# A change to a kernel

A Trainium2 kernel in raw Bass for eight cores. Each change is traced through the code before it is run; then its result is given, and at the end why.

## The inputs

From the reference program:

~~~python
kernel_name = 'mk_seq_postln_d1_jaxref_2048_64ac91'
~~~

The reference program's inputs, by name, type and shape, before any split over the cores:

~~~text
L0_attn_x: float32 [1, 8192, 2048]
L0_attn_Wq: float32 [2048, 2048]
L0_attn_Wk: float32 [2048, 2048]
L0_attn_Wv: float32 [2048, 2048]
L0_attn_Wo: float32 [2048, 2048]
L0_attn_dog_params: float32 [32, 7]
L0_attn_sinks: float32 [32]
L0_ffn_weight: float32 [2048, 2048]
L0_ffn_lora_A: float32 [8, 16, 2048]
L0_ffn_lora_B: float32 [8, 2048, 16]
L0_ffn_router_w: float32 [8, 2048]
~~~

## The kernel

This version passes the check below. Parts that the changes do not touch are left out, as marked.

~~~python
import numpy as np
import contextlib
import concourse.bass as bass
import concourse.mybir as mybir
from concourse.bass_utils import run_bass_kernel_spmd
F32 = mybir.dt.float32
BF16 = mybir.dt.bfloat16
ALU = mybir.AluOpType
ACT = mybir.ActivationFunctionType
NCORES = 8
DM = 2048
TOWN = 1024
NPAIR = 16
NSTEP = 64
NI = 16
# ... lines 16 to 26 left out
    if hh == 0:
        return u % 2 == 1 and 8 <= u < 104
    return 4 <= u < 120
def by_array(m):
    return [(u, hh) for u in (2 * m, 2 * m + 1) for hh in range(2) if not by_dma(u, hh)]
def pv_steps():
    due, at = [], {}
    for m in range(NSTEP + 1):
        if due and m >= due[0][0]:
            at[m] = due.pop(0)[1:]
        if m < NSTEP:
            pr, n, j = split(m)
# ... lines 39 to 51 stand in the diff
            units.append(("v", pr // 2, 6))
        if pr < 15:
# ... lines 54 to 75 stand in the diff
NWO = len(WOUT)
for _g in range(8):
# ... lines 78 to 84 stand in the diff
COPY_V = {x: n + 1 for n, x in enumerate(x for x in ARRAY_TR if not (x[0] >= 120 and x[0] % 2))}
COPY_S = {x: n + 1 for n, x in enumerate(x for x in ARRAY_TR if x[0] >= 120 and x[0] % 2)}
FFN_ORDER = [(t, 0) for t in range(4)] + [(0, 1), (1, 1)]
FFN_ORDER += [(t, oc) for oc in range(1, 4) for t in range(4)][2:]
FFN_ORDER += [(4, 0), (4, 1)]
FFN_ORDER += [(t, oc) for t in range(4, 8) for oc in range(4)
              if (t, oc) not in ((4, 0), (4, 1), (7, 3))]
FFN_ORDER += [(7, 3), (7, 4)]
FFN_NO = {x: n + 1 for n, x in enumerate(FFN_ORDER)}
def build_program(nc):
    x_in = nc.dram_tensor("xt", [3 * 128, NI * 512], F32, kind="ExternalInput")
    xr_in = nc.dram_tensor("xr", [TOWN, DM], F32, kind="ExternalInput")
    wq_in = nc.dram_tensor("wq", [NPAIR * 128, NI * 128], F32, kind="ExternalInput")
    wk_in = nc.dram_tensor("wk", [NPAIR * 128, NI * 128], F32, kind="ExternalInput")
    wv_in = nc.dram_tensor("wv", [8 * 128, NI * 256], F32, kind="ExternalInput")
    wo_in = nc.dram_tensor("wo", [4 * 128, NI * 512], F32, kind="ExternalInput")
    wt_in = nc.dram_tensor("wt", [4 * 128, NI * 512], F32, kind="ExternalInput")
    ar_in = nc.dram_tensor("ar", [128, NI * 136], F32, kind="ExternalInput")
# ... lines 103 to 113 left out
    def take(n):
        off = top[0]
        top[0] += (n + 15) // 16 * 16
        assert top[0] <= NB, top[0]
        return off
    XT = [take(8192) for _ in range(3)]
    AT = take(16384)
    WO0 = take(8192)
    LATE0 = top[0]
    WK, WQ = [0, 0], [0, 0]
    WK[0], WQ[0] = take(2048), take(2048)
    WK[1], WQ[1] = take(2048), take(2048)
    WV = [take(4096) for _ in range(2)]
    LATE1 = top[0]
    KT = [take(1536) for _ in range(2)]
    QT = [take(1024) for _ in range(2)]
    VS = [take(3072) for _ in range(2)]
    PB = [[take(642) for _ in range(PBN[0])], [take(642) for _ in range(PBN[1])]]
    PT = [[take(2560) for _ in range(2)] for _ in range(2)]
    BI = [[take(2 * 640) for _ in range(2)] for _ in range(2)]
    TB = [[take(2 * 640) for _ in range(2)] for _ in range(2)]
    SX = [take(2 * 642) for _ in range(2)]
# ... lines 136 to 138 left out
    NSK = take(2 * 32)
    STA = [take(2 * 8) for _ in range(4)]
    LNS = [take(2 * 40) for _ in range(8)]
    DGP = SX[1]
    SETUP = PT[0][0]
    WO = [WO0] + XT
    R1 = [WV[0], WK[0], WV[1], WK[1]] + [LATE1 + 4096 * t for t in range(4)]
    WT = [LATE1 + 16384, WO0, XT[0], XT[1]]
# ... lines 147 to 152 left out
    assert LATE0 + 16384 <= LATE1 and RTS[1] + 128 <= LATE2
    def b(off, *dims, row=0, rows=128):
        return bass.AP(sb, row * NB + off, [[NB, rows]] + [list(d) for d in dims])
    def f(off, *dims, row=0, rows=128):
        return bass.AP(sf, row * NF + off // 2, [[NF, rows]] + [list(d) for d in dims])
    ctx = contextlib.ExitStack()
    psP = ctx.enter_context(nc.psum_tensor("psP", [128, 512], F32))
    psV = ctx.enter_context(nc.psum_tensor("psT", [128, 512], F32))
    psT = psV.bitcast(BF16)
    psS = [ctx.enter_context(nc.psum_tensor(f"psS{i}", [128, 1536], F32)) for i in range(2)]
    def p(t, off, *dims, row=0, rows=128):
        pitch = 1024 if t is psT else 1536 if t is psS[0] or t is psS[1] else 512
        return bass.AP(t, row * pitch + off, [[pitch, rows]] + [list(d) for d in dims])
    banks = [(psP, 0)] + [(psS[i // 3], 512 * (i % 3)) for i in range(6)]
    def bank(k, *dims, off=0):
        return p(banks[k][0], banks[k][1] + off, *dims)
# ... lines 169 to 175 stand in the diff
    d_bias = [[sem(f"d_bias{i}{h}") for h in range(2)] for i in range(2)]
    d_tr = [[[sem(f"d_tr{n}{h}{c}") for c in range(4)] for h in range(2)] for n in range(2)]
    d_wo = [[sem(f"d_wo{i}{q}") for q in range(4)] for i in range(4)]
    d_wt = [sem(f"d_wt{i}") for i in range(4)]
    d_ar, d_bt = sem("d_ar"), sem("d_bt")
    d_r = [sem(f"d_r{t}") for t in range(8)]
    d_yt = [sem(f"d_yt{t}") for t in range(8)]
    d_out = sem("d_out")
    s_proj, s_sc, s_tr, s_pv = sem("s_proj"), sem("s_sc"), sem("s_tr"), sem("s_pv")
    s_wo, s_rt, s_xt, s_ffn = sem("s_wo"), sem("s_rt"), sem("s_xt"), sem("s_ffn")
    s_par, s_flag, s_bm, s_rec, s_norm = (sem("s_par"), sem("s_flag"), sem("s_bm"),
                                          sem("s_rec"), sem("s_norm"))
    s_unv, s_add, s_stat, s_aggr, s_n1 = (sem("s_unv"), sem("s_add"), sem("s_stat"),
                                          sem("s_aggr"), sem("s_n1"))
    s_gate, s_scx, s_shift, s_n2v, s_huge = (sem("s_gate"), sem("s_scx"), sem("s_shift"),
                                             sem("s_n2v"), sem("s_huge"))
    s_parx, s_tab, s_sink, s_exp, s_ev = (sem("s_parx"), sem("s_tab"), sem("s_sink"),
                                          sem("s_exp"), sem("s_ev"))
    s_at, s_uns, s_log, s_rs, s_yb = (sem("s_at"), sem("s_uns"), sem("s_log"), sem("s_rs"),
                                      sem("s_yb"))
# ... lines 196 to 208 stand in the diff
        return d_wv[g % 2][q], 32 * (g // 2) + (16 if g % 2 == 0 else 32)
    def wo_at(oc, i):
        return d_wo[oc][i // 4], 64
    TR_DMA = {}
    for u in range(2 * NSTEP):
        for hh in range(2):
            if by_dma(u, hh):
                n, c = u // 4 % 2, u % 4
                TR_DMA[u, hh] = sum(1 for v in range(u % 8, u + 1, 8) if by_dma(v, hh)) * 16
    def tr_done(u, hh):
        if by_dma(u, hh):
            return d_tr[u // 4 % 2][hh][u % 4], TR_DMA[u, hh]
# ... lines 221 to 241 left out
    def tbank_before(m, done):
        for v, hh in reversed(by_array(m)[:done]):
            return (s_uns, COPY_S[v, hh]) if (v, hh) in COPY_S else (s_unv, COPY_V[v, hh])
        for k in range(m - 1, -1, -1):
            if k in PV_AT:
                return s_at, half(*PV_AT[k])
            for v, hh in reversed(by_array(k)):
                return (s_uns, COPY_S[v, hh]) if (v, hh) in COPY_S else (s_unv, COPY_V[v, hh])
        return None
    DST, TA, TU, GG = [SETUP + 2 * GW * k for k in range(4)]
    def col(k, n=1, step=1):
        return f(DGP + 2 * k, [step, n], rows=32)
    def row(off, c0=0, n=GW):
        return f(off + 2 * c0, [1, n], rows=32)
    z, mu = col(1, 2, 3), col(2, 2, 3)
    az, ez, dz, eq, lz, sp, ac, nb_, na1, ncc = (
        col(12, 2), col(14, 2), col(16, 2), col(18, 2), col(20, 2), col(22, 2), col(24, 2),
        col(26, 2), col(28), col(29))
    flg = f(CID + 8, [1, 1])
    def rest_add_no(t, oc):
        return NWO + FFN_NO[t, oc]
    WO_LAST = {t: max(WOUT["wo", t, oc, i0, i1] for oc in range(4) for i0, i1 in
                      ((0, 16), (15, 16)) if ("wo", t, oc, i0, i1) in WOUT) for t in range(8)}
    N1_ORDER = sorted(range(8), key=lambda t: WO_LAST[t])
    N1_NO = {t: n + 1 for n, t in enumerate(N1_ORDER)}
    WHOLE = [x for x in ORDER if x[0] == "wo" and x[4] == 16]
    STAT_NO = {x[1:3]: n + 1 for n, x in enumerate(WHOLE)}
    NSTAT = len(WHOLE)
    def tensor(t):
        held = {}
        free = dict.fromkeys(range(7))
        def need(at):
            if at is not None and held.get(at[0], 0) < at[1]:
                held[at[0]] = at[1]
                t.wait_ge(at[0], at[1])
        def project(unit, k):
            kind, a, c = unit[:3]
            if kind == "k":
# ... lines 280 to 286 stand in the diff
                                   b(XT[c] + i * 512, [1, 512]), start=(i == 0),
                                   stop=(i == NI - 1))
                    if i == NI - 1:
                        ins.then_inc(s_proj, 1)
                    yield 512
            elif kind == "q":
# ... lines 293 to 299 stand in the diff
                                   b(XT[c + 1] + i * 512, [1, 512]), start=(i == 0),
                                   stop=(i == NI - 1))
                    if i == NI - 1:
                        ins.then_inc(s_proj, 1)
                    yield 512
            elif kind == "v":
                for side in range(2):
                    blk, part = (c + side) // 4, (c + side) % 4
# ... lines 308 to 314 stand in the diff
                                       b(XT[blk] + i * 512 + part * 128, [1, 128]),
                                       b(WV[a % 2] + i * 256, [1, 256]), start=(i == 0),
                                       stop=(i == NI - 1))
                        if side == 1 and i == NI - 1:
                            ins.then_inc(s_proj, 1)
                        yield 256
            elif kind == "v1":
# ... lines 322 to 329 stand in the diff
                        ins.then_inc(s_proj, 1)
                    yield 256
            else:
                tt, oc, i0, i1 = unit[1:]
                for i in range(i0, i1):
                    if i % 4 == 0 or i == i0:
                        need(wo_at(oc, i))
                        need((s_at, half(min(i + 3, i1 - 1), tt // 4)))
                    if i == i0:
                        need(free[k])
                    ins = t.matmul(bank(k, [1, 512]), b(AT + i * 1024 + tt * 128, [1, 128]),
                                   b(WO[oc] + i * 512, [1, 512]), start=(i == i0),
                                   stop=(i == i1 - 1))
                    if i == i1 - 1:
                        ins.then_inc(s_wo, 1)
                    yield 512
                free[k] = (s_add, WOUT[unit])
                return
            free[k] = (s_ev, PROJ[unit])
        def run(live, cols=None):
            while live is not None and (cols is None or cols > 0):
                done = next(live, None)
                if done is None:
                    return
                if cols is not None:
                    cols -= done
        def in_turn(*lives):
# ... lines 357 to 366 stand in the diff
            need((s_ev, PROJ["k", pr, n + 1]))
            need((s_ev, PROJ["q", pr, n]))
            for which, base, c0, w in ((0, T0, 0, 384), (0, T0, 384, 256),
                                       (1, T1, 0, 256), (1, T1, 256, 384)):
                tile = n * 4 + 2 * j + which
                for hh in range(2):
                    need(free[1 + 3 * hh + (base + c0) // 512])
                    ins = t.matmul(
                        p(psS[hh], base + c0, [1, w]),
                        b(QT[pr % 2] + tile * 128, [1, 128], row=64 * hh, rows=64),
                        b(KT[pr % 2] + tile * 128 + c0, [1, w], row=64 * hh, rows=64),
                        start=True, stop=True, tile_position=(64 * hh, 0))
                    if which == 1:
                        ins.then_inc(s_sc, 1)
            for hh in range(2):
                free[1 + 3 * hh] = (s_bm, 4 * m + hh + 1)
                free[2 + 3 * hh] = free[3 + 3 * hh] = (s_bm, 4 * m + hh + 3)
        def transpose(m, turn):
            u, hh = by_array(m)[turn]
            t.wait_ge(s_norm, 2 * u + hh + 1)
            need(tbank_before(m, turn))
            for k in range(5):
                ins = t.transpose(p(psT, k * 128, [1, 128]),
                                  b(pslot(u, hh) + k * 128, [1, 128]), b(IDB, [1, 128]))
            ins.then_inc(s_tr, 1)
        def pv(pr, n, bank_free):
            g, u = pr // 2, pr * 8 + n * 4
            for c in range(4):
                for hh in range(2):
                    need(pt_done(u + c, hh))
            need(bank_free)
            for kb in (3, 4, 2, 5, 1, 6, 0, 7):
                c0, c1 = max(0, kb - 4), min(3, kb)
                need((s_ev, PROJ["v", g, n * 4 + kb]))
                for hh in range(2):
                    ins = t.matmul(
                        p(psV, c0 * 128, [1, (c1 - c0 + 1) * 128], row=64 * hh, rows=64),
                        b(VS[g % 2] + (n * 4 + kb) * 256 + ((2 * pr + hh) % 4) * 64, [1, 64]),
# ... lines 405 to 423 stand in the diff
            run(live)
# ... lines 425 to 431 stand in the diff
        spare = [2, 4, 5, 6, 1, 3, 0]
        for x in LATE[1:3]:
            k = spare.pop(0)
            run(project(x, k))
            spare.append(k)
        pv(15, 1, tbank_before(64, 0))
        for x in LATE[3:]:
            k = spare.pop(0)
            run(project(x, k))
            spare.append(k)
        for oc in range(4):
            for tt in range(4, 8):
                k = spare.pop(0)
                run(project(("wo", tt, oc, 0, 16), k))
                spare.append(k)
        def router(tt):
            k = spare.pop(0)
            need((d_ar, 16))
            need((d_yt[tt], 16))
            need(free[k])
            for i in range(NI):
                ins = t.matmul(bank(k, [1, 136]), b(AT + i * 1024 + tt * 128, [1, 128]),
                               b(ART + i * 136, [1, 136]), start=(i == 0), stop=(i == NI - 1))
            ins.then_inc(s_rt, 1)
            free[k] = (s_scx, tt + 1)
            spare.append(k)
        def low_transpose(tt):
            need((s_scx, tt + 1))
            need((s_se, tt) if tt else (s_at, 32))
            t.transpose(p(psT, 0, [1, 128]), b(SCX[tt % 4], [1, 128]),
                        b(IDB, [1, 128])).then_inc(s_xt, 1)
        def ffn(tt, oc, c0=0, w=512):
            k = spare.pop(0)
            need((d_wt[oc], 256))
            need((d_yt[tt], 16))
            need(free[k])
            for i in range(NI):
                t.matmul(bank(k, [1, w]), b(AT + i * 1024 + tt * 128, [1, 128]),
                         b(WT[oc] + i * 512 + c0, [1, w]), start=(i == 0), stop=False)
            return k
        def ffn_low(tt, oc, k, c0=0, w=512, slot=None):
            need((s_se, tt + 1))
            need((d_bt, 16))
            t.matmul(bank(k, [1, w]), b(SCT[tt], [1, 128]), b(BTT + oc * 512 + c0, [1, w]),
                     start=False, stop=True).then_inc(s_ffn, 1)
            free[k] = (s_add, rest_add_no(tt, oc if slot is None else slot))
            spare.append(k)
        for tt in range(4):
# ... lines 480 to 491 left out
        for x, k in zip(((2, 0), (3, 0), (0, 1), (1, 1)), on[2:]):
            ffn_low(*x, k)
        rest = [(tt, oc) for oc in range(1, 4) for tt in range(4)][2:]
        for idx, (tt, oc) in enumerate(rest):
# ... lines 496 to 498 left out
            if idx >= 8:
                low_transpose(idx - 4)
        for oc in range(2):
            k = ffn(4, oc)
            low_transpose(6 + oc)
            ffn_low(4, oc, k)
        for tt in range(4, 8):
            for oc in range(4):
                if (tt, oc) not in ((4, 0), (4, 1), (7, 3)):
                    ffn_low(tt, oc, ffn(tt, oc))
        ends = [ffn(7, 3, 0, 256), ffn(7, 3, 256, 256)]
# ... lines 510 to 517 stand in the diff
        v.tensor_tensor(az, az, z, ALU.min).then_inc(s_par, 1)
        v.wait_ge(s_parx, 1)
        v.tensor_scalar_add(dz, ez, 1.0).then_inc(s_par, 1)
        v.wait_ge(s_parx, 2)
        v.tensor_scalar_add(dz, dz, -1.0).then_inc(s_par, 1)
        v.wait_ge(s_par, 4)
        v.tensor_single_scalar(eq, dz, 0.0, ALU.is_equal).then_inc(s_par, 1)
        v.wait_ge(s_par, 5)
        v.tensor_tensor(dz, dz, eq, ALU.add).then_inc(s_par, 1)
        v.wait_ge(s_par, 6)
        v.tensor_tensor(lz, lz, eq, ALU.add).then_inc(s_par, 1)
        v.wait_ge(s_par, 7)
        v.reciprocal(dz, dz).then_inc(s_par, 1)
        v.wait_ge(s_par, 8)
        v.tensor_tensor(lz, lz, dz, ALU.mult).then_inc(s_par, 1)
        v.wait_ge(s_par, 9)
        v.tensor_tensor(lz, lz, ez, ALU.mult).then_inc(s_par, 1)
        v.wait_ge(s_par, 10)
        v.scalar_tensor_tensor(out=sp, in0=z, scalar=0.0, in1=lz, op0=ALU.max,
                               op1=ALU.add).then_inc(s_par, 1)
        v.wait_ge(s_par, 11)
        v.tensor_scalar_mul(sp, sp, SQ2).then_inc(s_par, 1)
        v.wait_ge(s_par, 12)
        v.reciprocal(ac, sp).then_inc(s_par, 1)
# ... lines 542 to 547 stand in the diff
        v.wait_ge(d_cid, 16)
        v.tensor_scalar(flg, f(CID, [1, 1]), 0.0, BIG, ALU.is_equal, ALU.mult).then_inc(s_flag, 1)
        v.wait_ge(s_parx, 4)
        v.wait_ge(s_par, 16)
        v.tensor_scalar(row(GG), row(TA), na1, ncc, ALU.mult, ALU.add).then_inc(s_par, 1)
        v.wait_ge(s_par, 17)
        v.wait_ge(s_parx, 6)
        v.scalar_tensor_tensor(out=row(GG), in0=row(TU), scalar=col(3), in1=row(GG),
                               op0=ALU.mult, op1=ALU.add).then_inc(s_par, 1)
        v.wait_ge(s_par, 18)
        v.memset(row(GG, 0, 128), BIG).then_inc(s_par, 1)
        v.wait_ge(s_par, 19)
        v.memset(row(GG, 640, GW - 640), BIG).then_inc(s_par, 1)
        def bias_min(u, hh):
# ... lines 562 to 571 left out
            v.tensor_tensor_reduce(
                out=f(SX[hh], [1, 640]), in0=p(psS[hh], T1 if c % 2 else T0, [1, 640]),
                in1=f(table, [1, 640]), scale=1.0, scalar=f(NSK + 2 * (2 * pr + hh), [1, 1]),
# ... lines 575 to 591 left out
        def wo_add(x, k):
            tt, oc, i0, i1 = x[1:]
            rc = R1[tt] + oc * 1024
            v.wait_ge(s_wo, WOUT[x])
            v.wait_ge(d_r[tt], 16)
            if i0:
                v.wait_ge(s_add, WOUT["wo", tt, oc, 0, i0])
            v.tensor_tensor(f(rc, [1, 512]), bank(k, [1, 512]), f(rc, [1, 512]),
                            ALU.add).then_inc(s_add, 1)
            if i1 == NI:
                v.wait_ge(s_add, WOUT[x])
                v.bn_stats(f(LNS[tt] + 12 * oc, [1, 6]), f(rc, [1, 512])).then_inc(s_stat, 1)
        for m in range(NSTEP):
            u = 2 * m
            turns = by_array(m)
            for w in (u, u + 1):
                for hh in range(2):
                    bias_min(w, hh)
            normalise(u)
            if len(turns) == 1:
                normalise(u + 1)
            for w, hh in turns:
                if w == u + 1 and hh == 0:
# ... lines 615 to 623 stand in the diff
            v.wait_ge(s_stat, no)
            v.bn_aggr(f(ls + 60, [1, 2]), f(ls, [1, 6 * slots])).then_inc(s_aggr, 1)
        def norm1(tt):
            ls, no = LNS[tt], N1_NO[tt]
            aggregate(tt, STAT_NO[tt, 3], 4)
            v.wait_ge(s_rs, no)
            v.tensor_scalar(f(R1[tt], [1, DM]), f(R1[tt], [1, DM]), f(ls + 60, [1, 1]),
                            f(ls + 64, [1, 1]), ALU.subtract, ALU.mult).then_inc(s_n1, 1)
        def huge():
            for k in range(2):
                v.memset(f(RTS[k] + 32, [1, 8]), HUGE).then_inc(s_huge, 1)
        spare = [2, 4, 5, 6, 1, 3, 0]
        wo_add(LATE[0], 0)
        rest = LATE[1:] + [("wo", tt, oc, 0, 16) for oc in range(4) for tt in range(4, 8)]
        for n, x in enumerate(rest):
            k = spare.pop(0)
            wo_add(x, k)
            spare.append(k)
            if n == 1:
                v.wait_ge(s_at, 32)
                huge()
            if x[2] == 3:
                norm1(x[1])
        def gate(tt):
            k = spare.pop(0)
            rs, g0 = RTS[tt % 2], 9 * tt
            lg, mx, rep, mr, ex, wd = (f(rs + 16 * j, [1, 8]) for j in range(6))
            nm, dn = f(rs + 96, [1, 1]), f(rs + 98, [1, 1])
            v.wait_ge(s_rt, tt + 1)
            if tt >= 2:
                v.wait_ge(s_scx, tt - 1)
            v.tensor_copy(lg, bank(k, [1, 8])).then_inc(s_gate, 1)
            v.wait_ge(s_gate, g0 + 1)
            v.max(out=mx, in_=lg).then_inc(s_gate, 1)
            v.wait_ge(s_gate, g0 + 2)
            if tt < 2:
                v.wait_ge(s_huge, tt + 1)
# ... lines 661 to 678 left out
            v.tensor_tensor(b(SCX[tt % 4], [16, 8], [1, 16]), bank(k, [16, 8], [1, 16], off=8),
                            f(rs + 80, [1, 8], [0, 16]), ALU.mult).then_inc(s_scx, 1)
            spare.append(k)
        def ffn_add(tt, oc, k, c0=0, w=512, slot=None):
            slot = oc if slot is None else slot
            rc = R1[tt] + oc * 1024 + 2 * c0
            no = FFN_NO[tt, slot]
            v.wait_ge(s_ffn, no)
            v.wait_ge(s_n1, N1_NO[tt])
            v.tensor_tensor(f(rc, [1, w]), bank(k, [1, w]), f(rc, [1, w]),
                            ALU.add).then_inc(s_add, 1)
            v.wait_ge(s_add, NWO + no)
            v.bn_stats(f(LNS[tt] + 12 * slot, [1, 6]), f(rc, [1, w])).then_inc(s_stat, 1)
        def norm2(tt):
            ls = LNS[tt]
            aggregate(tt, NSTAT + FFN_NO[tt, 4 if tt == 7 else 3], 5 if tt == 7 else 4)
# ... lines 695 to 702 left out
        for tt in range(4):
            gate(tt)
        on = [spare.pop(0) for _ in range(4)]
        ffn_add(0, 0, on[0])
        spare.append(on[0])
        on.append(spare.pop(0))
        ffn_add(1, 0, on[1])
        spare.append(on[1])
        on.append(spare.pop(0))
        for x, k in zip(((2, 0), (3, 0), (0, 1), (1, 1)), on[2:]):
# ... lines 713 to 715 left out
        for idx, (tt, oc) in enumerate(rest):
            k = spare.pop(0)
# ... lines 718 to 723 left out
        for tt in range(4, 8):
            for oc in range(4):
                if (tt, oc) != (7, 3):
                    k = spare.pop(0)
# ... lines 728 to 731 left out
        ends = [spare.pop(0), spare.pop(0)]
# ... lines 733 to 735 left out
    def scalar(s):
# ... lines 737 to 748 left out
        def evacuate(unit, k):
            kind, a, c = unit[:3]
            s.wait_ge(s_proj, PROJ[unit])
            if kind == "k":
                if a >= 2 and c == 0:
                    s.wait_ge(s_sc, 16 * (a - 1))
                s.activation(b(KT[a % 2] + c * 512, [1, 512]), bank(k, [1, 512]),
                             ACT.Copy).then_inc(s_ev, 1)
            elif kind == "q":
                if a >= 2 and c == 0:
                    s.wait_ge(s_sc, 16 * (a - 1))
                s.activation(b(QT[a % 2] + c * 512 + 127, [128, 4], [-1, 128]),
                             bank(k, [128, 4], [1, 128]), ACT.Copy,
                             scale=-SCALE).then_inc(s_ev, 1)
            elif kind == "v":
                if a >= 2 and c == 0:
                    s.wait_ge(s_pv, half(2 * a - 3, 1))
                s.activation(b(VS[a % 2] + c * 256, [1, 512]), bank(k, [1, 512]),
                             ACT.Copy).then_inc(s_ev, 1)
            else:
                s.activation(b(VS[0] + c * 256, [1, 256]), bank(k, [1, 256]),
                             ACT.Copy).then_inc(s_ev, 1)
# ... lines 771 to 776 left out
        def new_tables(pr, c):
            if pr:
                s.wait_ge(s_bm, 2 * (8 * pr - 6 + c) + 2)
            if c == 0:
                s.wait_ge(s_flag, 3)
# ... lines 782 to 789 left out
        def exponent(u, hh):
            pr, n, c = u // 8, u // 4 % 2, u % 4
            st = STA[u % 4]
            if n == 0 and c == 0:
                if u:
                    s.wait_ge(s_exp, 2 * u + hh - 1)
                s.activation(f(SX[hh] + 2 * 640, [1, 1]), f(NSK + 2 * (2 * pr + hh), [1, 1]),
# ... lines 797 to 800 left out
            if slot_before[u, hh] is not None:
                at, no = tr_done(slot_before[u, hh], hh)
                s.wait_ge(at, no)
            s.activation(b(pslot(u, hh), [1, 641]), f(SX[hh], [1, 641]), ACT.Exp,
                         bias=f(st + 4 * hh + 2, [1, 1]), scale=-1.0,
                         accum_out=f(st + 8 + 2 * hh, [1, 1])).then_inc(s_exp, 1)
        def unload(u, hh):
            pr, n, c = u // 8, u // 4 % 2, u % 4
            s.wait_ge(s_tr, TR_NO[u, hh])
            s.wait_ge(s_pv, half(pr - 1, n))
            s.activation(b(PT[n][hh] + c * 640, [1, 640]), p(psT, 0, [1, 640]),
                         ACT.Copy).then_inc(s_uns, 1)
        def keep_a(pr, n):
            s.wait_ge(s_pv, half(pr, n))
            s.activation(b(AT + pr * 1024 + n * 512, [1, 512]), p(psV, 0, [1, 512]),
# ... lines 816 to 832 stand in the diff
            if n == 1 and pr + 1 < NPAIR:
                new_tables(pr + 1, j)
            turns = by_array(m)
# ... lines 836 to 843 stand in the diff
        def scales(tt, no):
            ls = LNS[tt]
            s.wait_ge(s_aggr, no)
            if no == 1:
                s.wait_ge(s_flag, 2)
            s.activation(f(ls + 66, [1, 1]), f(ls + 62, [1, 1]), ACT.Ln,
                         bias=f(CID + 12, [1, 1])).then_inc(s_log, 1)
            s.wait_ge(s_log, no)
            s.activation(f(ls + 64, [1, 1]), f(ls + 66, [1, 1]), ACT.Exp,
                         scale=-0.5).then_inc(s_rs, 1)
        def y_cast(tt):
            s.wait_ge(s_n1, N1_NO[tt])
# ... lines 856 to 858 left out
        for tt in range(4):
            scales(tt, tt + 1)
        for tt in range(4):
            y_cast(tt)
        for tt in range(4, 8):
# ... lines 864 to 881 left out
        for tt in range(4):
            gate_exp(tt)
        for tt in range(4):
            low_unload(tt)
        rest = [(tt, oc) for oc in range(1, 4) for tt in range(4)][2:]
        for idx, (tt, oc) in enumerate(rest):
            if oc == 3:
                norm2(tt)
            if idx in (1, 3, 5, 7):
                gate_exp(4 + idx // 2)
            if idx >= 8:
                low_unload(idx - 4)
        low_unload(6)
        low_unload(7)
        for tt in range(4, 8):
            norm2(tt)
    def gpsimd(g):
        def load(dst, src, row0, cols, c0, width, done):
            g.dma_start(out=b(dst, [1, width]),
# ... lines 901 to 914 stand in the diff
        def load_wv(grp):
            if grp >= 2:
                g.wait_ge(s_proj, PROJ["v", grp - 2, 10])
            for q in range(8):
                load(WV[grp % 2] + 512 * q, wv_in, grp * 128, NI * 256, 512 * q, 512,
                     d_wv[grp % 2][q // 2])
        def load_wv0(q):
            load(WV[0] + 1024 * q, wv_in, 0, NI * 256, 1024 * q, 1024, d_wv[0][q])
        def load_wo(oc):
            for q in range(16):
                load(WO[oc] + 512 * q, wo_in, oc * 128, NI * 512, 512 * q, 512,
                     d_wo[oc][q // 4])
        def load_wt(oc):
            for q in range(16):
                load(WT[oc] + 512 * q, wt_in, oc * 128, NI * 512, 512 * q, 512, d_wt[oc])
        def load_r(tt):
# ... lines 931 to 938 stand in the diff
        g.wait_ge(s_fill, 1)
        g.affine_select(b(IDB, [1, 128]), b(IDB, [1, 128]), [[-1, 128]], ALU.is_equal, zero,
# ... lines 941 to 956 stand in the diff
            if n == 1 and j == 0:
                if pr + 2 < NPAIR:
                    load_wk(pr + 2)
                    load_wq(pr + 2)
                if pr == 14:
                    g.wait_ge(s_proj, max(PROJ["k", 14, 2], PROJ["q", 14, 1]))
                    load_r(1)
            if n == 0 and j == 1 and pr % 2 == 1:
                if pr // 2 + 2 < 8:
                    load_wv(pr // 2 + 2)
                if pr == 13:
                    g.wait_ge(s_proj, PROJ["v", 6, 10])
                    load_r(0)
                    for u in (99, 101, 103):
                        at, no = tr_done(u, 0)
                        g.wait_ge(at, no)
                    load_wo(0)
        for u in (118, 119):
            at, no = tr_done(u, 1)
            g.wait_ge(at, no)
        g.wait_ge(s_proj, max(PROJ["k", 15, 0], PROJ["v", 7, 10]))
        load_r(2)
        load_wo(1)
        g.wait_ge(s_proj, max(PROJ["k", 15, 2], PROJ["q", 15, 1]))
        load_r(3)
        load_wo(2)
        load_wo(3)
        g.wait_ge(s_at, 32)
        load_wt(0)
        load(ART, ar_in, 0, NI * 136, 0, NI * 136, d_ar)
        load(BTT, bt_in, 0, DM, 0, DM, d_bt)
        for oc in range(3):
            g.wait_ge(s_wo, WOUT["wo", 7, oc, 0, 16])
# ... lines 990 to 995 stand in the diff
        y.dma_start(out=bass.AP(g_dram, 0, [[GW, 32], [1, GW]]), in_=row(GG)).then_inc(d_g, 16)
        def load_bias(pr):
            if pr >= 2:
                y.wait_ge(s_bm, 2 * (8 * pr - 9) + 2)
            for hh in range(2):
                y.dma_start(out=f(BI[pr % 2][hh], [1, 640]),
                            in_=bass.AP(g_dram, (2 * pr + hh) * GW, [[1, 128], [1, 640]])
                            ).then_inc(d_bias[pr % 2][hh], 16)
        def transpose(u, hh):
            pr, n, c = u // 8, u // 4 % 2, u % 4
            y.wait_ge(s_norm, 2 * u + hh + 1)
            if pr and c == 0:
                y.wait_ge(s_pv, half(pr - 1, n))
            y.dma_start_transpose(out=b(PT[n][hh] + c * 640, [128, 5], [1, 128]),
# ... lines 1010 to 1020 stand in the diff
                    if by_dma(u, hh):
                        transpose(u, hh)
            if n == 1 and j == 1 and pr + 2 < NPAIR:
                load_bias(pr + 2)
        y.wait_ge(s_at, 32)
        for tt in range(4, 8):
            y.dma_start(out=f(R1[tt], [1, DM]),
                        in_=bass.AP(xr_in, tt * 128 * DM, [[DM, 128], [1, DM]])
                        ).then_inc(d_r[tt], 16)
        def store(tt, c0, c1):
            y.dma_start(out=bass.AP(y_out, tt * 128 * DM + c0, [[DM, 128], [1, c1 - c0]]),
                        in_=f(R1[tt] + 2 * c0, [1, c1 - c0])).then_inc(d_out, 16)
        for tt in range(8):
# ... lines 1034 to 1036 left out
        for tt in range(7):
# ... lines 1038 to 1056 left out
def kernel(L0_attn_x, L0_attn_Wq, L0_attn_Wk, L0_attn_Wv, L0_attn_Wo,
# ... lines 1058 to 1061 left out
    def cols(w, width):
        w = np.asarray(w, dtype=f32)
        n = w.shape[1] // width
        return np.ascontiguousarray(
            w.reshape(NI, 128, n, width).transpose(2, 1, 0, 3).reshape(n * 128, NI * width))
# ... lines 1067 to 1069 left out
    wo = cols(L0_attn_Wo, 512)
# ... lines 1071 to 1086 left out
    for c in range(NCORES):
# ... lines 1088 to 1090 left out
        xt = xs.reshape(3, 512, NI, 128).transpose(0, 3, 2, 1).reshape(3 * 128, NI * 512)
        in_maps.append({
            "xt": np.ascontiguousarray(xt), "xr": flip(own),
            "wq": wq, "wk": wk, "wv": wv, "wo": wo, "wt": wt, "ar": ar, "bt": bt,
            "dog": dog, "snk": snk, "cid": np.full((128, 4), float(c), f32),
        })
    res = run_bass_kernel_spmd(nc, in_maps, core_ids=list(range(NCORES)))
    y = np.concatenate([flip(r["y"]) for r in res.results], axis=0)
    return y.reshape(1, 8192, DM)
~~~

## The check

Each version is built for the chip and then run in the instruction-level simulator with its race detector on. The run must end, and the outputs must be finite and agree with the reference within bounds. A version can fail by a data race, a semaphore race, a deadlock, NaN or inf, wrong values, a read of memory that it has not written, or a refusal by the build. The simulator fills memory that was never written with NaN and refuses most reads of bytes that still belong to an earlier tile. The race detector takes semaphore waits and drains, with what follows from them, as order. Queue order serves between TensorE's matmuls and transposes, except in the row-tile case below; on another engine it does not order a compute instruction's write after an earlier compute instruction's read, whatever the distance. It also counts as data races, when nothing orders them, two engines on one PSUM bank and 32-partition quadrant, reads included; two matmuls from different row tiles of one tiling mode into one bank and quadrant; and two Pool instructions in which different Q7 cores both read or both write the same 16 partitions, the cores being counted from each operand's start partition. A wait on an engine's compute instruction covers its earlier compute instructions. Most reads of SBUF or PSUM bytes last written under another tensor's name are refused, padding included.

## Change 1, to the kernel above

~~~diff
--- before.py
+++ after.py
@@ -39,13 +39,14 @@
             if j == 1:
                 due.append((m + (2 if by_dma(2 * m, 1) else 1), pr, n))
     return at
+OPEN_BANK = (6, 0, 1, 2, 3, 4)
 PV_AT = pv_steps()
 PV_STEP = {half: m for m, half in PV_AT.items()}
 def dense_plan():
     opening = [("k", 0, 0), ("k", 1, 0)] + [("v1", 0, t) for t in range(4)]
-    opening += [("q", 0, 0), ("k", 0, 1), ("k", 1, 1)]
-    units = [("v", 0, 4), ("v", 0, 6), ("k", 0, 2), ("q", 0, 1), ("q", 1, 0),
-             ("v", 0, 8), ("v", 0, 10)]
+    opening += [("k", 0, 1), ("k", 1, 1)] + [("v1", 0, t) for t in range(4, 8)]
+    opening += [("q", 0, 0)]
+    units = [("q", 1, 0), ("k", 0, 2), ("v", 0, 8), ("v", 0, 10)]
     for pr in range(1, NPAIR):
         units += [("k", pr, 2), ("q", pr, 1)]
         if pr % 2 == 0:
@@ -54,22 +55,21 @@
             units += [("k", pr + 1, 0), ("k", pr + 1, 1), ("q", pr + 1, 0)]
             tiles = (8, 10) if pr % 2 == 0 else (0, 2, 4)
             units += [("v", pr // 2 + pr % 2, t) for t in tiles]
-    begun = [(0, 0), (1, 0), (2, 0), (3, 0), (0, 1)]
+    begun = [(t, oc) for oc in range(2) for t in range(4)][:126 - len(units)]
+    full = [(t, oc) for oc in range(4) for t in range(4) if (t, oc) not in begun]
     units += [("wo", t, oc, 0, 15) for t, oc in begun]
-    late = [("wo", t, oc, 0, 16) for t, oc in ((1, 1), (2, 1), (3, 1), (0, 2), (1, 2))]
+    late = [("wo", t, oc, 0, 16) for t, oc in full[:5]]
     late += [("wo", t, oc, 15, 16) for t, oc in begun]
-    late += [("wo", t, oc, 0, 16) for t, oc in ((2, 2), (3, 2), (0, 3), (1, 3), (2, 3), (3, 3))]
+    late += [("wo", t, oc, 0, 16) for t, oc in full[5:]]
+    units += late
     first, second = {}, {}
     for m in range(NSTEP):
-        if m == 63:
-            units += late
-        first[m] = units.pop(0) if units else None
-        second[m] = units.pop(0) if units else None
+        first[m], second[m] = units.pop(0), units.pop(0)
     return opening, first, second, units
 OPENING, FIRST, SECOND, LATE = dense_plan()
 ORDER = list(OPENING)
 for _m in range(NSTEP):
-    ORDER += [x for x in (FIRST[_m], SECOND[_m]) if x]
+    ORDER += [FIRST[_m], SECOND[_m]] + ([("q", 0, 1)] if _m == 0 else [])
 ORDER += LATE + [("wo", t, oc, 0, 16) for oc in range(4) for t in range(4, 8)]
 PROJ = {x: n + 1 for n, x in enumerate(x for x in ORDER if x[0] != "wo")}
 WOUT = {x: n + 1 for n, x in enumerate(x for x in ORDER if x[0] == "wo")}
@@ -78,7 +78,7 @@
     for _t in range(0, 12, 2):
         if ("v", _g, _t) in PROJ:
             PROJ["v", _g, _t + 1] = PROJ["v", _g, _t]
-for _t in range(4):
+for _t in range(8):
     PROJ["v", 0, _t] = PROJ["v1", 0, _t]
 ARRAY_TR = [x for m in range(NSTEP) for x in by_array(m)]
 TR_NO = {x: n + 1 for n, x in enumerate(ARRAY_TR)}
@@ -169,7 +169,7 @@
     def sem(name):
         return ctx.enter_context(nc.semaphore(name))
     d_dog, d_cid, d_snk, d_g = sem("d_dog"), sem("d_cid"), sem("d_snk"), sem("d_g")
-    d_x = [[sem(f"d_x{i}{q}") for q in range(4)] for i in range(3)]
+    d_x = [[sem(f"d_x{i}{q}") for q in range(8)] for i in range(3)]
     d_wk = [[sem(f"d_wk{i}{q}") for q in range(4)] for i in range(2)]
     d_wq = [[sem(f"d_wq{i}{q}") for q in range(4)] for i in range(2)]
     d_wv = [[sem(f"d_wv{i}{q}") for q in range(4)] for i in range(2)]
@@ -196,13 +196,9 @@
     s_gex, s_se, s_n2s = sem("s_gex"), sem("s_se"), sem("s_n2s")
     s_fill = sem("s_fill")
     def wk_at(pr, q):
-        if pr < 2:
-            return d_wk[pr][0], 16
-        return d_wk[pr % 2][q], 16 * (pr // 2 + (q == 0))
+        return d_wk[pr % 2][q], 16 * (pr // 2 + 1)
     def wq_at(pr, q):
-        if pr < 2:
-            return d_wq[pr][0], 16
-        return d_wq[pr % 2][q], 16 * (pr // 2 + (q == 0))
+        return d_wq[pr % 2][q], 16 * (pr // 2 + 1)
     def wv_at(g, q):
         if g == 0:
             return d_wv[0][q], 16
@@ -280,7 +276,8 @@
                 for i in range(NI):
                     if i % 4 == 0:
                         need(wk_at(a, i // 4))
-                        need((d_x[c][i // 4], 16))
+                    if i % 2 == 0:
+                        need((d_x[c][i // 2], 16))
                     if i == 0:
                         need(free[k])
                     ins = t.matmul(bank(k, [1, 512]), b(WK[a % 2] + i * 128, [1, 128]),
@@ -293,7 +290,8 @@
                 for i in range(NI):
                     if i % 4 == 0:
                         need(wq_at(a, i // 4))
-                        need((d_x[c + 1][i // 4], 16))
+                    if i % 2 == 0:
+                        need((d_x[c + 1][i // 2], 16))
                     if i == 0:
                         need(free[k])
                     ins = t.matmul(bank(k, [1, 512]), b(WQ[a % 2] + i * 128, [1, 128]),
@@ -308,7 +306,8 @@
                     for i in range(NI):
                         if i % 4 == 0:
                             need(wv_at(a, i // 4))
-                            need((d_x[blk][i // 4], 16))
+                        if i % 2 == 0:
+                            need((d_x[blk][i // 2], 16))
                         if i == 0:
                             need(free[k])
                         ins = t.matmul(bank(k, [1, 256], off=256 * side),
@@ -322,8 +321,12 @@
                 for i in range(NI):
                     if i % 4 == 0:
                         need(wv_at(0, i // 4))
-                        need((d_x[0][i // 4], 16))
-                    ins = t.matmul(bank(k, [1, 256]), b(XT[0] + i * 512 + c * 128, [1, 128]),
+                    if i % 2 == 0:
+                        need((d_x[c // 4][i // 2], 16))
+                    if i == 0:
+                        need(free[k])
+                    ins = t.matmul(bank(k, [1, 256]),
+                                   b(XT[c // 4] + i * 512 + c % 4 * 128, [1, 128]),
                                    b(WV[0] + i * 256, [1, 256]), start=(i == 0),
                                    stop=(i == NI - 1))
                     if i == NI - 1:
@@ -357,10 +360,12 @@
             lives = list(lives)
             while lives:
                 for live in list(lives):
-                    for _ in range(4):
-                        if next(live, None) is None:
+                    for _ in range(2):
+                        done = next(live, None)
+                        if done is None:
                             lives.remove(live)
                             break
+                        yield done
         def scores(m):
             pr, n, j = split(m)
             need((s_ev, PROJ["k", pr, n]))
@@ -405,19 +410,22 @@
                         b(PT[n][hh] + c0 * 640 + (kb - c0) * 128, [512, c1 - c0 + 1], [1, 128]),
                         start=(kb == 3), stop=(kb == 7), tile_position=(0, 64 * hh))
             ins.then_inc(s_pv, 1)
-        in_turn(project(OPENING[0], 0), project(OPENING[1], 1),
-                *(project(OPENING[2 + k], 2 + k) for k in range(4)))
-        in_turn(project(OPENING[6], 5), project(OPENING[7], 6), project(OPENING[8], 0))
+        run(in_turn(*(project(OPENING[k], k) for k in range(6))))
+        run(in_turn(*(project(OPENING[6 + k], OPEN_BANK[k]) for k in range(6))))
+        run(project(OPENING[12], 5))
         t.wait_ge(s_fill, 2)
         live = project(FIRST[0], 0)
         for m in range(NSTEP):
             scores(m)
             run(live)
-            live = project(SECOND[m], 1 if m in PV_AT else 3) if SECOND[m] else None
+            live = project(SECOND[m], 1 if m in PV_AT or m == 0 else 3)
+            size = 8192
+            if m == 0:
+                live, size = in_turn(live, project(("q", 0, 1), 3)), 16384
             turns = by_array(m)
             share = {1: (0.5,), 2: (0.36, 0.33), 4: (0.25, 0.2, 0.25, 0.2)}[len(turns)]
             for turn in range(len(turns)):
-                run(live, 8192 * share[turn])
+                run(live, size * share[turn])
                 if turn == len(turns) - 1 and m not in PV_AT:
                     run(live)
                 transpose(m, turn)
@@ -425,7 +433,7 @@
             if m in PV_AT:
                 pv(*PV_AT[m], tbank_before(m, len(turns)))
             after = FIRST[m + 1] if m + 1 < NSTEP else LATE[0]
-            live = project(after, 0) if after else None
+            live = project(after, 0)
             if m not in PV_AT:
                 run(live, 1536)
         run(live)
@@ -510,8 +518,6 @@
         ffn_low(7, 3, ends[0], 0, 256, 3)
         ffn_low(7, 3, ends[1], 256, 256, 4)
     def vector(v):
-        v.wait_ge(d_snk, 16)
-        v.tensor_scalar_mul(f(NSK, [1, 32]), f(NSK, [1, 32]), -1.0).then_inc(s_flag, 1)
         v.wait_ge(d_dog, 16)
         v.tensor_scalar_mul(az, z, -1.0).then_inc(s_par, 1)
         v.wait_ge(s_par, 1)
@@ -542,6 +548,8 @@
         v.wait_ge(s_par, 13)
         v.scalar_tensor_tensor(out=nb_, in0=mu, scalar=-1.0, in1=ac, op0=ALU.mult,
                                op1=ALU.mult).then_inc(s_par, 1)
+        v.wait_ge(d_snk, 16)
+        v.tensor_scalar_mul(f(NSK, [1, 32]), f(NSK, [1, 32]), -1.0).then_inc(s_flag, 1)
         v.memset(f(CID + 12, [1, 1]), EPS).then_inc(s_flag, 1)
         v.tensor_scalar_mul(na1, col(0), -1.0).then_inc(s_par, 1)
         v.tensor_scalar_mul(ncc, col(6), -1.0).then_inc(s_par, 1)
@@ -615,9 +623,9 @@
                     normalise(w)
                 if (w, hh) in COPY_V:
                     unload(w, hh)
-            if FIRST[m] and FIRST[m][0] == "wo":
+            if FIRST[m][0] == "wo":
                 wo_add(FIRST[m], 0)
-            if SECOND[m] and SECOND[m][0] == "wo":
+            if SECOND[m][0] == "wo":
                 wo_add(SECOND[m], 1 if m in PV_AT else 3)
         def aggregate(tt, no, slots):
             ls = LNS[tt]
@@ -816,17 +824,18 @@
                          ACT.Copy).then_inc(s_at, 1)
         for k in range(6):
             evacuate(OPENING[k], k)
+        for k in range(6):
+            evacuate(OPENING[6 + k], OPEN_BANK[k])
+        evacuate(OPENING[12], 5)
         new_tables(0, 0)
         new_tables(0, 1)
-        for x, k in zip(OPENING[6:], (5, 6, 0)):
-            evacuate(x, k)
         for m in range(NSTEP):
             pr, n, j = split(m)
             u = 2 * m
             for w in (u, u + 1):
                 for hh in range(2):
                     exponent(w, hh)
-            if FIRST[m] and FIRST[m][0] != "wo":
+            if FIRST[m][0] != "wo":
                 evacuate(FIRST[m], 0)
             if n == 0 and j == 0:
                 next_tables(pr)
@@ -836,8 +845,10 @@
             for turn, (w, hh) in enumerate(turns):
                 if (w, hh) in COPY_S:
                     unload(w, hh)
-            if SECOND[m] and SECOND[m][0] != "wo":
-                evacuate(SECOND[m], 1 if m in PV_AT else 3)
+            if SECOND[m][0] != "wo":
+                evacuate(SECOND[m], 1 if m in PV_AT or m == 0 else 3)
+            if m == 0:
+                evacuate(("q", 0, 1), 3)
             if m in PV_AT:
                 keep_a(*PV_AT[m])
         keep_a(15, 1)
@@ -901,14 +912,17 @@
                         in_=bass.AP(src, row0 * cols + c0, [[cols, 128], [1, width]])
                         ).then_inc(done, 16)
         def load_x(blk, q):
-            load(XT[blk] + q * 2048, x_in, blk * 128, NI * 512, q * 2048, 2048, d_x[blk][q])
+            load(XT[blk] + q * 1024, x_in, blk * 128, NI * 512, q * 1024, 1024, d_x[blk][q])
+        def load_wk_piece(pr, q):
+            load(WK[pr % 2] + 512 * q, wk_in, pr * 128, NI * 128, 512 * q, 512, d_wk[pr % 2][q])
         def load_wk(pr):
-            g.wait_ge(s_proj, PROJ["k", pr - 2, 2])
+            if pr >= 2:
+                g.wait_ge(s_proj, PROJ["k", pr - 2, 2])
             for q in range(4):
-                load(WK[pr % 2] + 512 * q, wk_in, pr * 128, NI * 128, 512 * q, 512,
-                     d_wk[pr % 2][q])
+                load_wk_piece(pr, q)
         def load_wq(pr):
-            g.wait_ge(s_proj, PROJ["q", pr - 2, 1])
+            if pr >= 2:
+                g.wait_ge(s_proj, PROJ["q", pr - 2, 1])
             for q in range(4):
                 load(WQ[pr % 2] + 512 * q, wq_in, pr * 128, NI * 128, 512 * q, 512,
                      d_wq[pr % 2][q])
@@ -931,8 +945,11 @@
             g.dma_start(out=f(R1[tt], [1, DM]),
                         in_=bass.AP(xr_in, tt * 128 * DM, [[DM, 128], [1, DM]])
                         ).then_inc(d_r[tt], 16)
-        load(WK[0], wk_in, 0, NI * 128, 0, 2048, d_wk[0][0])
+        load_wk_piece(0, 0)
         load_x(0, 0)
+        load_wk_piece(1, 0)
+        load_wv0(0)
+        load_x(0, 1)
         zero = g.alloc_register("fillzero")
         g.reg_mov(zero, 0.0)
         g.memset(b(IDB, [1, 128]), 1.0).then_inc(s_fill, 1)
@@ -941,16 +958,18 @@
                         base=0, channel_multiplier=1).then_inc(s_fill, 1)
         g.iota(f(DST, [1, GW], rows=32), [[-1, GW]], base=639, channel_multiplier=0,
                allow_small_or_imprecise_dtypes=True).then_inc(s_fill, 1)
-        load(WK[1], wk_in, 128, NI * 128, 0, 2048, d_wk[1][0])
-        load_wv0(0)
         for q in range(1, 4):
-            load_x(0, q)
+            load_wk_piece(0, q)
+            load_wk_piece(1, q)
+            load_x(0, 2 * q)
             load_wv0(q)
-        load(WQ[0], wq_in, 0, NI * 128, 0, 2048, d_wq[0][0])
-        for blk in (1, 2):
-            for q in range(4):
-                load_x(blk, q)
-        load(WQ[1], wq_in, 128, NI * 128, 0, 2048, d_wq[1][0])
+            load_x(0, 2 * q + 1)
+        for q in range(8):
+            load_x(1, q)
+        load_wq(0)
+        load_wq(1)
+        for q in range(8):
+            load_x(2, q)
         load_wv(1)
         for m in range(NSTEP):
             pr, n, j = split(m)
@@ -990,6 +1009,7 @@
             load_wt(oc + 1)
     def sync(y):
         y.dma_start(out=f(DGP, [1, 8], rows=32), in_=dog_in.ap()).then_inc(d_dog, 16)
+        y.wait_ge(d_x[0][1], 16)
         y.dma_start(out=f(CID, [1, 4]), in_=cid_in.ap()).then_inc(d_cid, 16)
         y.dma_start(out=f(NSK, [1, 32]), in_=snk_in.ap()).then_inc(d_snk, 16)
         y.wait_ge(s_par, 20)
@@ -1010,11 +1030,12 @@
                                   in_=b(pslot(u, hh), [1, 640])
                                   ).then_inc(d_tr[n][hh][c], 16)
         y.wait_ge(d_g, 16)
+        y.wait_ge(d_x[1][7], 16)
         load_bias(0)
         for m in range(NSTEP):
             pr, n, j = split(m)
             if m == 0:
-                y.wait_ge(d_x[2][3], 16)
+                y.wait_ge(d_x[2][7], 16)
                 load_bias(1)
             for u in (2 * m, 2 * m + 1):
                 for hh in range(2):
~~~

### Trace

1. Hunks in order.
 - Plan: adds `OPEN_BANK`; reorders `OPENING` (13 units, eight `v1`); cuts `units`; `begun` and `full` are now computed; `late` joins `units`; ("q",0,1) is placed in `ORDER` after m=0.
 - `PROJ["v",0,t]` aliases for t<8.
 - `d_x` 4→8 semaphores per block; `wk_at`/`wq_at` per quarter.
 - Tensor projections wait `d_x[..][i // 2]`; `v1` takes `XT[c // 4]` and `need(free[k])`.
 - `in_turn` becomes a yielding generator; the opening runs as 6+6+1; m=0 interleaves SECOND[0] (bank 1) and ("q",0,1) (bank 3).
 - Vector: the NSK negation moves later; None tests go.
 - Scalar: evacuation follows the new opening.
 - Gpsimd: `load_x` in eighths, weight quarters, new load order.
 - Sync: waits on `d_x` before CID/NSK and before the bias loads.

2. Semaphore budget and values. `d_x` grows from 12 to 24; the printed names come to about 148 in all, below the 256 on the core that the Trainium skill's overview page gives, of which some are reserved. `wk_at(0,q)` asks 16 and `load_wk_piece(0,q)` gives one 16; for pr=2 it asks 32 after a second piece that waited `PROJ["k",0,2]`. `wq_at` follows the same count. Each `d_x[blk][q]` gets one DMA of 1024 columns, which is i=2q and 2q+1 at 512 each, so `i // 2` matches. This closes.

3. Opening trip. The first `in_turn` gives two matmuls per unit per round. In round 8 the units issue their 16th matmul in list order, so `s_proj` counts 1..6 match `PROJ`. The 17th `next` sets `free[k]`. The second batch uses banks 6,0,1,2,3,4: bank 6 has no holder, bank 0 waits `s_ev` for ("k",0,0), banks 1 to 4 wait for k10 and v1 0 to 2. ("q",0,0) on bank 5 waits for v1 3. Scalar evacuates `OPENING[6 + k], OPEN_BANK[k]`, then `OPENING[12], 5`: same banks, same order. Closed.

4. m=0. FIRST[0]=("q",1,0) on bank 0. SECOND[0]=("k",0,2) on bank 1 and ("q",0,1) on bank 3 interleave by two; k finishes before q, matching `ORDER`. The size 16384 is 32 × 512. There are four turns at m=0, and the last `run(live)` drains the pair, since m=0 is not in `PV_AT`. `scores(2)` needs k02 and q01, both evacuated at the end of scalar's m=0. Banks 1 and 3 are gated by `free`, set from `s_bm`. Closed.

5. Could setup hang or lose an order? Sync waits `d_x[0][1]`, issued by gpsimd before its memset with no wait in front. Vector waits `d_dog` first, later `d_snk`, then `d_cid`; all arrive. `s_flag` still goes 1 (NSK), 2 (EPS), 3 (flag) on one engine. The GG store still precedes the bias loads through `d_g`. No cycle.

6. Late plan by count. Initial units 4; pr 1..15 give 30 (k2, q1); even pr gives 7 ("v",.,6); pr<15 gives 14×3=42 and tiles 7×2+7×3=35. Total 118. So `[:126 - len(units)]` is `[:8]`: `begun` = (0..3,0),(0..3,1). `full` = (0,2),(1,2),(2,2),(3,2),(0,3),(1,3),(2,3),(3,3). In all 118+8+16=142; 128 are popped, 14 remain as LATE. At m=63 the units are (0,2) and (1,2).
 LATE: [0] (2,2), [1] (3,2), [2] (0,3), [3..10] the eight pieces with i0=15, in order (0,0)..(3,0),(0,1)..(3,1), [11..13] (1,3),(2,3),(3,3).

7. Are the loads early enough for the begun units? (2,0) is at m=60 and needs `d_r[2]`, which waits the hh=1 transposes of u=118 and 119 at m=59, and v 7,10 at m=57. (3,0) needs `load_r(3)`, gated by units of m=58. WO[1] is needed at m=61 under the same gates. No gate lies later than its consumer, so there is no deadlock there.

8. The order inside LATE is the next question: does anything assume that oc 3 comes last for its row? Vector says `if x[2] == 3:` then `norm1(x[1])`. In `rest`, n=0 is (3,2) and n=1 is ("wo",0,3,0,16). So `norm1(0)` is called at n=1. The units ("wo",0,0,15,16) and ("wo",0,1,15,16) are LATE[3] and LATE[7], which are later in vector's own program.

9. What has written LNS[0] by then? `wo_add` writes `LNS[tt] + 12 * oc` only under `if i1 == NI:`. The begun pieces have i1=15, so they add into R1 but make no statistics. By n=1 row 0 has had oc 2 (m=63) and oc 3: slots 2 and 3. Slots 0 and 1, floats 0 to 11, have none. `aggregate(0, STAT_NO[0, 3], 4)` waits `s_stat` for 5: the whole units so far are (0,2),(1,2),(2,2),(3,2),(0,3), so the wait is met. Then `bn_aggr(..., f(ls, [1, 6 * slots]))` reads 24 floats, 12 of them never written by any printed instruction. LNS has its own `take(2 * 40)`, and no printed alias covers it. In the older plan `late[:5]` ended at (1,2), so every 15..16 piece preceded oc 3.

10. Does some wait hold `norm1(0)` back? It is one program in order; `huge()` waits only `s_at` 32. `N1_ORDER` sorts by `WO_LAST`; row 0's last unit is (0,1,15,16), the earliest of the four, so `N1_NO[0]` is 1. Scalar's `scales(0, 1)` answers `s_aggr` 1. Nothing blocks, and the read happens.

11. Consequences. The unwritten slots hold NaN in the simulator; were the read let through, mean and variance would spoil, `scales` would give NaN, and the `tensor_scalar` over R1[0] would write it on. Next, LATE[3] reads and writes R1[0] with waits on `s_wo`, `d_r` and an old `s_add` value only, none on `s_n1`. The Trainium skill's VectorE page says the drain does not make a same-engine read-after-write safe, so that is also a data race, and it is met later than the `bn_aggr`.

12. Ranking. The certain and earliest fault is the `bn_aggr` of row 0 reading two statistics slots that nothing has written; the race on R1[0] comes later in vector's program. The opening, the loads and the m=0 interleave hold. The forecast is a failure by a read of never-written memory; that it shows up as NaN is the nearest alternative.

Verdict before the run: it reads memory that it has not written, or goes out of bounds (chance of passing: 3 in 100).

### Result

The version deadlocked.

~~~text
DeadlockException: Deadlock detected!
simulate(): machine quiescent with 5 timeline(s) still parked — deadlock:
  Core 0: PE waits for ACT, ACT waits for PE.
  Core 0: PE is stuck at I-4966 (EventSemaphore, just before kernel.py:343): s_at (Sem239) is 28 and must be >= 29. ACT I-10439 (Activation, kernel.py:823) would add 1, but comes 1 instruction after I-10438, where ACT is stuck; 3 more instructions would add to it.
  Core 0: ACT is stuck at I-10438 (EventSemaphore, just before kernel.py:823): s_pv (Sem214) is 28 and must be >= 29. PE I-5020 (Matmult, kernel.py:407) would add 1, but comes 54 instructions after I-4966, where PE is stuck; 3 more instructions would add to it.
  Core 0: DVE is stuck at I-8239 (EventSemaphore, just before kernel.py:598): s_tr (Sem213) is 74 and must be >= 75. PE I-4983 (Matmult, kernel.py:394) would add 1, but comes 17 instructions after I-4966, where PE is stuck; 17 more instructions would add to it.
  Core 0: PL is stuck at I-10942 (EventSemaphore, just before kernel.py:945): d_tr113 (Sem171) is 224 and must be >= 240. SP I-11477 (DmaTransposeAnt, kernel.py:1029) would add 16, but comes 1 instruction after I-11476, where SP is stuck.
  Core 0: SP is stuck at I-11476 (EventSemaphore, just before kernel.py:1029): s_norm (Sem223) is 238 and must be >= 240. DVE I-8245 (TensorScalarPtr, kernel.py:591) would add 1, but comes 6 instructions after I-8239, where DVE is stuck; 17 more instructions would add to it.
~~~

## Trying a fix

PE needs `s_at` 29, which ACT adds after the PV matmuls that PE itself issues later. The non-`wo` list shrank to 118 units, so FIRST[59] and SECOND[59] are 15-tile `wo` pieces. At i=12 they ask for `half(14, 0)`, 29. That PV half is due at m=57+2=59, behind both pieces, so neither can finish; DVE, SP and Pool wait behind them. The older plan had 121 units and began pieces at SECOND[60]. A repair can be to need no pair 14 at m=59: cut those two pieces at tile 14 and resume there, which keeps the opening and fills every slot. The same plan puts oc 3 of row 0 before its remaining pieces (steps 8 to 11), so `norm1(0)` would read unwritten statistics; all oc 3 units must follow the pieces.

~~~diff
--- before.py
+++ after.py
@@ -58,8 +58,9 @@
     begun = [(t, oc) for oc in range(2) for t in range(4)][:126 - len(units)]
     full = [(t, oc) for oc in range(4) for t in range(4) if (t, oc) not in begun]
-    units += [("wo", t, oc, 0, 15) for t, oc in begun]
-    late = [("wo", t, oc, 0, 16) for t, oc in full[:5]]
-    late += [("wo", t, oc, 15, 16) for t, oc in begun]
-    late += [("wo", t, oc, 0, 16) for t, oc in full[5:]]
+    cut = [(t, oc, 14 if len(units) + k < 120 else 15) for k, (t, oc) in enumerate(begun)]
+    units += [("wo", t, oc, 0, e) for t, oc, e in cut]
+    late = [("wo", t, oc, 0, 16) for t, oc in full[:4]]
+    late += [("wo", t, oc, e, 16) for t, oc, e in cut]
+    late += [("wo", t, oc, 0, 16) for t, oc in full[4:]]
     units += late
     first, second = {}, {}
~~~

The pieces at m=59 ask only for `half(13, 0)`, 27, already reached at 28. From m=60 the others follow the PV half they need. `wo_add` takes the resume point from `i0`, so 14 works, and `WO_LAST` is still set by oc 3. LATE keeps 14 units; its third is now a resumed piece needing `s_at` 31, before the last PV half. The remaining risk is a race in the new opening or in a left-out line, which the deadlock may have hidden. Chance of passing: 82 in 100.

The patched version passed the check.

The run confirms that the patch cures the cycle; nothing was run on a chip. It gives up one early tile, i=14, in each of two pieces, and the early place of ("wo",0,3,0,16). "all oc 3 units must follow the pieces" is too strong: each row's oc 3 has to follow that row's pieces, or `if x[2] == 3:` and its `STAT_NO` wait could be mended instead. No run tested the reordering alone.

## Why change 1 failed

An engine runs its stream in order, so a wait must not need a count that depends on that engine's own later work. The rule comes from the code and the message; the Trainium skill's page on debugging hangs lists unsatisfiable waits as a cause. Before the change, the spacing of the list put the first piece after the PV half it needs. A chip would hang too, because the waits are real instructions.

The trace in hindsight. Step 7 asked whether loads were early enough for the begun units, checked `d_r` and `WO`, and concluded "No gate lies later than its consumer, so there is no deadlock there". It did not test the gate of the stationary operand, `need((s_at, half(min(i + 3, i1 - 1), tt // 4)))`. Step 6 already had the count of units; halving it gives the step, to be compared with the one from `due.append((m + (2 if by_dma(2 * m, 1) else 1), pr, n))`. Step 12's forecast therefore missed the earlier stop, and step 10's "Nothing blocks" fails because the run does not reach `norm1`.

Steps 8 and 9 hold on the printed code. Their fault was masked by the deadlock and no run showed it. The patched version does not have it, since its `late` puts the resumed pieces ahead of `full[4:]`, which holds the oc 3 units of rows 0 to 3.

To carry over. When a change alters the length or the order of a static list of units, recompute the step of each moved unit and compare every semaphore it needs, operand evacuation included, with where the same in-order engine issues the work that feeds it.
